# A change to a kernel

A Trainium2 kernel in raw Bass. Each change is traced through the code before it is run; then its result is given, and at the end why.

## The inputs

The reference program's inputs, by name, type and shape:

~~~text
L0_attn_x: float32 [1, 1024, 256]
L0_attn_Wq: float32 [256, 2048]
L0_attn_Wk: float32 [256, 512]
L0_attn_Wv: float32 [256, 512]
L0_attn_Wo: float32 [2048, 256]
L0_attn_lam: float32 [16]
L0_ffn_gate_w: float32 [704, 256]
L0_ffn_up_w: float32 [704, 256]
L0_ffn_down_w: float32 [256, 704]
L0_ffn_gate_s: float32 [704]
L0_ffn_up_s: float32 [704]
L0_ffn_down_s: float32 [256]
L1_attn_Wq: float32 [256, 2048]
L1_attn_Wk: float32 [256, 2048]
L1_attn_Wv: float32 [256, 2048]
L1_attn_conv_q: float32 [2048, 4]
L1_attn_conv_k: float32 [2048, 4]
L1_attn_conv_v: float32 [2048, 4]
L1_attn_A_log: float32 [1, 1, 16, 1]
L1_attn_Wfa: float32 [256, 128]
L1_attn_Wfb: float32 [128, 2048]
L1_attn_dt_bias: float32 [2048]
L1_attn_Wb: float32 [256, 16]
L1_attn_Wga: float32 [256, 128]
L1_attn_Wgb: float32 [128, 2048]
L1_attn_norm_w: float32 [128]
L1_attn_Wo: float32 [2048, 256]
L1_ffn_lut: float32 [16]
L1_ffn_gate_idx: int32 [688, 256]
L1_ffn_up_idx: int32 [688, 256]
L1_ffn_down_idx: int32 [256, 688]
~~~

## The kernel

This version passes the check below. Parts that the changes do not touch are left out, as marked.

~~~python
from contextlib import ExitStack
import concourse.bass as bass
from concourse import mybir
F32 = mybir.dt.float32
I32 = mybir.dt.int32
ALU = mybir.AluOpType
ACT = mybir.ActivationFunctionType
P = 128
S = 1024
D = 256
NT = S // P
KC = D // P
HALF = S // 2
H = 16
G = 4
WIN = 64
WK = P + WIN
F0 = 704
F1 = 688
MT = 6
# ... lines 21 to 26 stand in the diff
LW = (UP1 + MT * D) // 2
W_Q, W_K, W_V, W_F, W_G, W_C, W_DT, W_AL, W_END = 0, 256, 512, 768, 896, 1024, 1036, 1037, 1038
def spread(steps, start, end):
    return [(start + (end - start) * i / len(steps), step) for i, step in enumerate(steps)]
def delta_rule_steps():
    levels = [("gate", hf) for hf in range(2)]
    levels += [("level", 0, gr) for gr in range(2)]
    for gr in range(2):
        levels += [("turn0", gr), ("level", 1, gr)]
    for lv in range(1, LEVELS):
        levels += [("left", lv, gr) for gr in range(2)]
        for gr in range(2):
            if lv + 1 < LEVELS:
                levels.append(("level", lv + 1, gr))
# ... lines 41 to 43 left out
    project = [("piece", 0), ("piece", 1), ("conv", 0, 0), ("piece", 2), ("conv", 0, 1), ("piece", 3), ("conv", 0, 2),
               ("conv", 1, 0), ("piece", 4), ("conv", 1, 1), ("piece", 5), ("conv", 1, 2), ("piece", 6),
               ("conv", 2, 0), ("piece", 7), ("conv", 2, 1), ("conv", 2, 2)]
    steps = [(at, "L", step) for at, step in spread(levels, 0.0, 1.0)]
    steps += [(at, "R", step) for at, step in spread(chunks, 0.005, 0.70)]
    steps += [(at, "R", step) for at, step in ((0.71, ("stats",)), (0.82, ("rows",)), (0.89, ("turn_out", 0)), (0.90, ("turn_out", 1)))]
# ... lines 50 to 56 stand in the diff
def banks_of(step):
    what = step[0]
    if what in ("piece", "gate", "norm", "own"):
        return (step[1] % 2,)
    if what == "norm_q":
        return (0,)
    if what == "turn_v":
        return (1 - step[1],)
    if what in ("level", "left"):
        return (2 + step[2],)
    if what == "turn0":
# ... lines 68 to 83 left out
        self.par, self.q = r % 2, (r - 2) // 2 % 2
# ... lines 85 to 87 left out
    def turn(self, b, *step):
        before = sum(b in banks_of(x) for x in self.steps[:self.steps.index(step)])
        if self.i is None:
            for lag, stage in enumerate("PLR"):
                before += min(max(self.r - lag, 0), H) * uses(stage, b)
            if b == 7:
                before += 4 * (max(self.r - 2, 0) // 2)
            return before
        before += sum((self.r - lag) * uses(stage, b) for lag, stage in enumerate("PLR"))
        each = 4 * uses("PLR", b)
        if b == 7:
            before += 2 * (self.r - 2 - self.par)
            each += 8
        return each * self.i + before
def wait(eng, sem, value):
    if isinstance(value, int) and value <= 0:
        return
    eng.wait_ge(sem, value)
# ... lines 106 to 108 left out
    def take(self, *shape, dt=F32):
        n = 1
        for s in shape:
            n *= s
        cols = n if dt in (F32, I32) else -(-n // 4)
        ap = self.whole[:, self.at:self.at + cols]
        self.at += cols
        assert self.at <= self.whole.shape[1], self.at
        if dt != F32:
            ap = ap.bitcast(dt)
        if len(shape) > 1:
            names = "abcd"[:len(shape)]
            ap = ap.rearrange(f"p ({' '.join(names)}) -> p {' '.join(names)}",
                              **{n: s for n, s in zip(names, shape)})
        return ap
def inner(fw, m):
    return min(P, fw - m * P)
def macaron(nc, x_in, small, ident_in, f0_up, f0_down, f0_ds, rope_in, mask_in,
            a_wq, a_wkv, a_wo, f1_idx, d_w, d_fa, d_wb, a_dwo, sel_in, out, w1_dram, beta_dram, count=6):
    with ExitStack() as ctx:
        def sb(name, shape, dt=F32):
            return ctx.enter_context(nc.sbuf_tensor(name, shape, dt))
        def sem(name):
            return ctx.enter_context(nc.semaphore(name))
        bank = [ctx.enter_context(nc.psum_tensor(f"bank{i}", [P, HALF], F32)) for i in range(8)]
        X = sb("x", [P, NT, D])
        XT = sb("xt", [P, KC, S])
        SM = sb("small_vectors", [P, C_END])
        ident = sb("ident", [P, P])
        stats = sb("ln_stats", [P, NT, 6])
        mv = sb("ln_mean_var", [P, NT, 2])
# ... lines 140 to 145 stand in the diff
        WU = A.take(2, KC, F0)
        WD = A.take(MT, D)
# ... lines 148 to 150 left out
        GT = A.take(2, HALF)
        HT = A.take(2, MT, HALF)
# ... lines 153 to 157 left out
        OT = arena[:, top:].rearrange("p (h s) -> p h s", h=H)
        WKV = arena[:, top + (H - 2) * S:].rearrange("p (k n) -> p k n", k=KC)
        WO = arena[:, 0:H * D].rearrange("p (h n) -> p h n", h=H)
        A = Arena(arena, H * D)
        YTR = arena[:, A.at:A.at + 2 * KC * HALF].rearrange("p (b n s) -> p b n s", b=2, n=KC)
        KZ = A.take(G, 2, WIN + S)
        COS = A.take(S)
# ... lines 165 to 171 stand in the diff
        WQ = A.take(2, KC, P)
# ... lines 173 to 181 stand in the diff
        DSUM = A.take(2, 1)
        DN = A.take(2, 2)
        assert A.at <= top, A.at
        A = Arena(arena)
        KD_WO = A.take(2, 2, D)
        DW = A.take(2, W_END)
        EPS6 = A.take(1)
# ... lines 189 to 195 left out
        RAW = A.take(3, 4 + S)
        CT = A.take(3, S)
        ZZ = A.take(S)
        ZC = A.take(S)
# ... lines 200 to 224 left out
        MKU = MK[:, 0:LEVELS * 64].rearrange("p (l n) -> p l n", l=LEVELS)
# ... lines 226 to 228 left out
        x_in_sem = [sem(f"x_loaded{i}") for i in range(2)]
        const_loaded = sem("const_loaded")
        consts_set = sem("consts_set")
        x_ready = sem("x_ready")
        ln_stat, ln_aggr, ln_eps = sem("ln_stat"), sem("ln_aggr"), sem("ln_eps")
        ln_rstd, ln_xn = sem("ln_rstd"), sem("ln_xn")
        ln_turned, xt_ready = sem("ln_turned"), sem("xt_ready")
        w_loaded = sem("ffn_w_loaded")
        gate_done, up_done, silu_done, h_done = sem("gate_done"), sem("up_done"), sem("silu_done"), sem("h_done")
        down_done, y_scaled = sem("down_done"), sem("y_scaled")
# ... lines 239 to 271 stand in the diff
                slot(Slot(None, r, stages))
            with eng.Fori(1, H // 4) as i:
                for r in range(4):
                    slot(Slot(i, r, "PLR"))
            slot(Slot(None, H, "LR"))
# ... lines 277 to 282 stand in the diff
                sp.dma_start(X[:, 4 * hf:4 * hf + 4, :], x_v[:, 4 * hf:4 * hf + 4, :]).then_inc(x_in_sem[hf], 16)
            sp.dma_start(SM[:], small).then_inc(const_loaded, 16)
            sp.dma_start(ident[:], ident_in).then_inc(const_loaded, 16)
# ... lines 286 to 290 left out
            def delta_rule_loads():
                sp.dma_start(FA, d_fa).then_inc(dr_const, 16)
                sp.dma_start(WB, d_wb).then_inc(dr_const, 16)
                sp.dma_start(MK, sel_in).then_inc(dr_const, 16)
# ... lines 295 to 310 left out
                with sp.Fori(1, H // 4) as i:
                    for q in range(2):
                        for par in range(2):
                            next_head(4 * i + 2 * q + par, par)
                        sp.wait_ge(free[7], pairs_done(2 * i + q - 1))
# ... lines 316 to 321 left out
            if count > 1:
# ... lines 323 to 326 left out
                    sp.dma_start(to, fr).then_inc(at_const, 16)
                for par in range(2):
# ... lines 329 to 339 stand in the diff
                sp.dma_start(IDX, f1_idx[:, LW:]).then_inc(idx_loaded, 16)
                sp.wait_ge(lut_acc, 4 * LUTN)
# ... lines 342 to 357 left out
        def _(pe):
# ... lines 359 to 366 left out
            def ffn_up(f, u, hf, tiles):
                fw = F0 if f < 2 else F1
                wait(pe, xt_ready, 2 * (2 * u + hf + 1))
                for m in tiles:
                    n = (2 * f + hf) * MT + m
                    rows = inner(fw, m)
# ... lines 373 to 380 left out
            def ffn_down(f, hf):
# ... lines 382 to 384 left out
                for pair in range(2):
# ... lines 386 to 389 left out
                    for j in range(2):
                        t = 2 * pair + j
                        for m in range(MT):
                            rows = inner(fw, m)
# ... lines 394 to 406 left out
            def attention():
# ... lines 408 to 418 left out
                for t in range(NT):
# ... lines 420 to 423 left out
                    last.then_inc(v_done, 1)
                def project(h, par, load):
                    pe.wait_ge(at_wq[par], load)
                    for hf in range(2):
                        pe.wait_ge(rope_read, 2 * (G + h) - 1 + hf)
# ... lines 429 to 432 left out
                def scores(h, par, t, g):
                    n = NT * h + t
                    if t == 0:
                        pe.wait_ge(rope_sum, 2 * G + h + 1)
                    wait(pe, sc_masked, n - 1)
                    pe.matmul(bank[t % 2][:, 0:2 * WK].rearrange("p (a k) -> p a k", a=2), QT[:, par, t * P:(t + 1) * P],
                              KZ[:, g, :, t * P:t * P + WK], start=True, stop=True).then_inc(sc_done, 1)
# ... lines 440 to 480 stand in the diff
                        if t == 3:
                            project(par + 1, 1 - par, 16 * (1 + par))
# ... lines 483 to 488 left out
                for par in range(2):
                    for t in range(NT):
# ... lines 491 to 502 stand in the diff
                    for m in range(KC):
                        wait(pe, wo_copied, 4 * a + 2 * hf + m - 1)
                        if hf == 0 and m == 0:
                            pe.wait_ge(ots[0], ots[1])
                        for h in range(H):
                            last = pe.matmul(bank[m][:], WO[:, h, m * P:(m + 1) * P], OT[:, h, hf * HALF:(hf + 1) * HALF],
# ... lines 509 to 543 left out
            def dr_piece(o, j):
# ... lines 545 to 556 left out
            def dr_gate(o, hf):
# ... lines 558 to 577 left out
            def dr_own(o, gr):
# ... lines 579 to 583 left out
                last.then_inc(full[gr], 1)
            def dr_level(o, lv, gr):
# ... lines 586 to 597 left out
                    last = pe.matmul(to, KL[:, par, c * P:(c + 1) * P], rhs, start=True, stop=True)
                last.then_inc(full[b], 1)
# ... lines 600 to 617 stand in the diff
                last.then_inc(full[b], 1)
            def dr_right(o, lv, gr):
# ... lines 620 to 622 left out
                pe.wait_ge(free[2 + gr], o.turn(2 + gr, "left", lv, gr) + 1)
# ... lines 624 to 647 left out
            def dr_solve(o, c):
                use(5, o.turn(5, "solve", c))
                r = RR[:, c % 2, :] if c else VB[:, o.par, 0, :]
                pe.matmul(bank[5][:, 0:P], YY[:, o.par, c, :], r, start=True, stop=True).then_inc(full[5], 1)
            def dr_update(o, c):
                pe.wait_ge(free[5], o.turn(5, "solve", c) + 1)
                if c < NT - 1:
                    pe.matmul(bank[5][:, 0:P], KT[:, o.par, c, :], DL[:, c % 2, :], start=True, stop=True).then_inc(full[5], 1)
                pe.matmul(bank[6][:, 0:P], MB[:, o.par, c, 1, :], DL[:, c % 2, :], start=(c == 0), stop=True).then_inc(full[6], 1)
            def dr_turn_out(o, gr):
                pe.wait_ge(on_ready, o.h + 1)
                use(7, o.turn(7, "turn_out", gr))
                for t in range(4):
                    last = pe.transpose(bank[7][:, t * P:(t + 1) * P], ONM[:, 4 * gr + t, :], ident[:])
                last.then_inc(full[7], 1)
# ... lines 663 to 669 stand in the diff
                                     OP[:, r, (j // 2) * HALF:(j // 2 + 1) * HALF], start=(r == 0), stop=(r == 1))
                last.then_inc(full[7], 1)
            def dr_slot(o):
                do = dict(piece=dr_piece, gate=dr_gate, norm=dr_norm, own=dr_own, norm_q=dr_norm_q, turn_v=dr_turn_v, level=dr_level,
                          turn0=dr_turn0, left=dr_left, right=dr_right, keys=dr_keys, predict=dr_predict,
                          solve=dr_solve, update=dr_update, turn_out=dr_turn_out, project=dr_project)
                for what, *args in o.steps:
                    if what in do:
                        do[what](o, *args)
            def delta_rule():
                dr_prelude()
                pe.wait_ge(dr_set, 1)
# ... lines 682 to 710 left out
        def _(act):
# ... lines 712 to 716 left out
            def silu(f, hf, tiles):
                fw = F0 if f < 2 else F1
                for m in tiles:
                    n = (2 * f + hf) * MT + m
                    rows = inner(fw, m)
                    act.wait_ge(gate_done, n + 1)
                    wait(act, h_done, n - 1)
                    scale = SM[0:rows, C_GS + m:C_GS + m + 1] if f < 2 else 1.0
# ... lines 725 to 731 left out
            def attention():
                ln_copy(1, 1)
                for t in range(NT):
                    act.wait_ge(v_done, t + 1)
                    act.copy(VV[:, t, :], bank[4 + t % 2][:]).then_inc(v_copied, 1)
                def exps(h, t):
                    n = NT * h + t
                    par = t % 2
                    act.wait_ge(sc_masked, n + 1)
                    wait(act, df_done, n - 1)
                    wait(act, den1, n - 3)
                    e = EX[:, t % 2, :, :]
                    for a in range(2):
                        last = act.activation(e[:, a, :], SMK[:, t % 2, a, :], ACT.Exp, bias=NMX[:, t % 2, a:a + 1],
                                              scale=-1.0, accum_out=ES[:, t % 4, a:a + 1])
                    last.then_inc(ex_done, 1)
# ... lines 748 to 756 stand in the diff
                    act.wait_ge(pt_done, n + 1)
                    wait(act, pv_done, n - 1)
                    b = bank[2 + t % 2]
                    act.copy(PT[0:WIN, t % 2, 0, :], b[0:WIN, 0:P])
# ... lines 761 to 775 stand in the diff
                with act.Fori(1, H // 2) as i:
# ... lines 777 to 787 stand in the diff
                    act.copy(YTR[:, n // 2, n % 2, :], bank[n % 2][:]).then_inc(wo_copied, 1)
            def dr_prelude():
                ln_copy(4, 1)
                for j in range(4):
                    act.wait_ge(f_done, j + 1)
                    last = act.copy(FT[:, j // 2, (j % 2) * HALF:(j % 2 + 1) * HALF], bank[j][:])
# ... lines 794 to 800 left out
            def dr_piece(o, j):
                x, hf = j // 2, j % 2
                if j == 0:
                    wait(act, kq1_ready, o.n)
                    wait(act, kl_ready, o.n)
                act.wait_ge(full[hf], o.turn(hf, "piece", j) + 1)
                cs = slice(hf * HALF, (hf + 1) * HALF)
                if x == 3:
                    act.activation(ZZ[:, cs], bank[hf][:], ACT.Identity, bias=DW[:, o.par, W_DT:W_DT + 1]).then_inc(free[hf], 1)
                    return
# ... lines 811 to 843 stand in the diff
            def dr_left(o, lv, gr):
                act.wait_ge(full[2 + gr], o.turn(2 + gr, "left", lv, gr) + 1)
                if lv > 1:
                    act.wait_ge(full[4], o.turn(4, "right", lv - 1, gr) + 1)
                act.mul(PM[:, 4 * gr:4 * gr + 4, :], bank[2 + gr][:].rearrange("p (c k) -> p c k", c=4),
                        -1.0).then_inc(free[2 + gr], 1)
            def dr_keys(o, gr):
                act.wait_ge(full[7], o.turn(7, "keys", gr) + 1)
                act.copy(KT[:, 1 - o.par, 4 * gr:4 * gr + 4, :], bank[7][:].rearrange("p (c k) -> p c k", c=4)).then_inc(free[7], 1)
            def dr_solve(o, c):
                act.wait_ge(full[5], o.turn(5, "solve", c) + 1)
                act.copy(DL[:, c % 2, :], bank[5][:, 0:P]).then_inc(free[5], 1)
            def dr_update(o, c):
                act.wait_ge(full[6], o.turn(6, "predict", c) + 1)
# ... lines 858 to 864 stand in the diff
                        do[what](o, *args)
            def delta_rule():
                dr_prelude()
                act.wait_ge(dr_set, 1)
# ... lines 869 to 886 left out
        def _(pool):
# ... lines 888 to 891 left out
            def attention():
                def rope_k(g):
                    pool.wait_ge(rope_read, 2 * g + 2)
                    for a in range(2):
                        r = slice(64 * a, 64 * a + 64)
                        pool.tensor_tensor(KZ[r, g, a, WIN:], RA[r], RB[r], ALU.add).then_inc(rope_sum, 1)
                def rope_q(h, par):
                    pool.wait_ge(rope_read, 2 * (G + h) + 2)
                    wait(pool, sc_done, NT * (h - 1))
                    pool.tensor_tensor(QT[:, par], RA, RB, ALU.add).then_inc(rope_sum, 1)
                pool.wait_ge(at_zero, 1)
                for g in range(G):
# ... lines 904 to 907 left out
                    for par in range(2):
                        rope_q(2 * i + par, par)
# ... lines 910 to 921 stand in the diff
            def delta_rule():
# ... lines 923 to 943 left out
        def _(dve):
# ... lines 945 to 958 left out
            def ln_norm(u, hf):
# ... lines 960 to 966 left out
            def ffn_hidden(f, hf, tiles):
                fw = F0 if f < 2 else F1
                wait(dve, down_done, 2 * (2 * (f - 1) + hf + 1) if f else 0)
                for m in tiles:
                    n = (2 * f + hf) * MT + m
                    rows = inner(fw, m)
# ... lines 973 to 1017 left out
            def ffn(f, u):
# ... lines 1019 to 1033 left out
                if u + 1 < count:
                    ln_stats(u + 1, 1)
                    ln_norm(u + 1, 1)
            def attention():
                dve.wait_ge(xt_ready, 8)
                dve.memset(KZ[0:64, :, 1, :], 0.0)
                dve.memset(KZ[64:P, :, 0, :], 0.0)
# ... lines 1041 to 1049 stand in the diff
                        dve.tensor_tensor(RA[:, cs], b[:], COS[:, cs], ALU.mult)
                        dve.tensor_tensor(RB[0:64, cs], b[64:P, :], SIN[64:P, cs], ALU.mult)
                        dve.tensor_tensor(RB[64:P, cs], b[0:64, :], SIN[0:64, cs], ALU.mult).then_inc(rope_read, 1)
                def mask(h, t):
                    n = NT * h + t
# ... lines 1055 to 1126 stand in the diff
                    x = X[:, 2 * n:2 * n + 2, :]
                    dve.tensor_tensor(x, bank[2 + n % 2][:].rearrange("p (t d) -> p t d", t=2), x,
                                      ALU.add).then_inc(x_ready, 1)
            def dr_conv(o, x, j):
                if j == 0:
                    for hf in range(2):
                        dve.wait_ge(free[hf], o.turn(hf, "piece", 2 * x + hf) + 1)
                else:
                    dve.wait_ge(conv_step, 9 * o.n + 3 * x + j)
                tap = W_C + 4 * x + 2 - j
                dve.scalar_tensor_tensor(out=CT[:, x], in0=RAW[:, x, 3 - j:3 - j + S], scalar=DW[:, o.par, tap:tap + 1],
                                         in1=CT[:, x], op0=ALU.mult, op1=ALU.add).then_inc(conv_step, 1)
            def dr_clamp(o):
                for hf in range(2):
                    dve.wait_ge(free[hf], o.turn(hf, "piece", 6 + hf) + 1)
                dve.tensor_scalar(ZC, ZZ, 40.0, None, ALU.min).then_inc(zc_ready, 1)
# ... lines 1143 to 1157 left out
            def dr_stats(o):
# ... lines 1159 to 1181 left out
            def dr_turn_v(o, gr):
# ... lines 1183 to 1185 left out
                dve.tensor_tensor(VB[:, o.par, 4 * gr:4 * gr + 4, :], bank[b][:].rearrange("p (c k) -> p c k", c=4),
                                  beta.broadcast_to([P, 4, P]), ALU.mult).then_inc(free[b], 1)
            def dr_soft(o):
                dve.wait_ge(zc_step, 2 * o.n + 2)
                dve.tensor_tensor(GG, ZC, ZZ, ALU.max).then_inc(gg_max, 1)
            def dr_key(o):
                n, par = o.n, o.par
                dve.wait_ge(rk_ready, n + 1)
                dve.tensor_tensor(KL[:, par], CT[:, 1], RAW[:, 2, 4:], ALU.mult).then_inc(kl_ready, 1)
                dve.wait_ge(kl_ready, n + 1)
                dve.wait_ge(dr_bb[par], (n - par) * 8 + 16)
                dve.tensor_tensor(KQ[:, par, 0], KL[:, par], BB[:, par], ALU.mult).then_inc(kb_ready, 1)
            def dr_query(o):
                n, par = o.n, o.par
                dve.wait_ge(kb_ready, n + 1)
                dve.wait_ge(gate_ready, n + 1)
                dve.tensor_tensor(KQ[:, par, 0], KQ[:, par, 0], GG, ALU.mult).then_inc(kq0_ready, 1)
# ... lines 1203 to 1209 stand in the diff
            def dr_level(o, lv, gr):
                m, par, b = o.m, 1 - o.par, 2 + gr
                dve.wait_ge(dr_const, 48)
                dve.wait_ge(full[b], o.turn(b, "level", lv, gr) + 1)
# ... lines 1214 to 1216 left out
                else:
                    dve.wait_ge(free[b], o.turn(b, "level", lv - 1, gr) + 1)
                if lv == 1:
                    dve.wait_ge(y0_ready, 2 * m + gr + 1)
# ... lines 1221 to 1227 stand in the diff
                s = 1 << lv
                cs = slice(gr * HALF, (gr + 1) * HALF)
                nb = HALF // s
# ... lines 1231 to 1241 left out
                left = t[:, :, 0, :].rearrange("p (w b) a -> p w b a", w=1).broadcast_to([P, 2, nb // 2, s])
# ... lines 1243 to 1246 left out
            def dr_turn0(o, gr):
                cg, b, par = slice(4 * gr, 4 * gr + 4), 2 + gr, 1 - o.par
                eye = ident[:].rearrange("p (a k) -> p a k", a=1).broadcast_to([P, 4, P])
                dve.wait_ge(free[b], o.turn(b, "level", 0, gr) + 1)
                dve.tensor_tensor(YY[:, par, cg, :], eye, MB[:, par, cg, 0, :], ALU.subtract).then_inc(y0_ready, 1)
                dve.wait_ge(full[b], o.turn(b, "turn0", gr) + 1)
                dve.tensor_tensor(XX[:, cg, :], eye, bank[b][:].rearrange("p (c k) -> p c k", c=4),
                                  ALU.subtract).then_inc(free[b], 1)
            def dr_right(o, lv, gr):
                s = 1 << lv
                par = 1 - o.par
                dve.wait_ge(dr_const, 48)
                dve.wait_ge(full[4], o.turn(4, "right", lv, gr) + 1)
                cg = slice(4 * gr, 4 * gr + 4)
                prod = bank[4][:].rearrange("p (c w b s) -> p c w b s", c=4, w=2, s=s)
                if lv == 1:
                    dve.wait_ge(free[2 + gr], o.turn(2 + gr, "turn0", gr) + 1)
# ... lines 1264 to 1270 stand in the diff
                    dve.copy_predicated(x, mask, prod[:, :, 0]).then_inc(x_sel, 1)
                y = YY[:, par, cg, :].rearrange("p c (b r s) -> p c b r s", r=2, s=s)[:, :, :, 1, :]
                mask = MKU[:, lv, :].rearrange("p (a b s) -> p a b s", a=1, s=s).broadcast_to([P, 4, 64 // s, s])
                dve.copy_predicated(y, mask, prod[:, :, 1]).then_inc(free[4], 1)
            def dr_slot(o):
                do = dict(conv=dr_conv, clamp=dr_clamp, predict=dr_predict, update=dr_update, stats=dr_stats, rows=dr_rows,
                          turn_out=dr_turn_out, project=dr_project, norm_q=dr_norm_q, turn_v=dr_turn_v, soft=dr_soft, key=dr_key, query=dr_query, own=dr_own,
                          level=dr_level, turn0=dr_turn0, right=dr_right)
# ... lines 1279 to 1317 left out
def tables():
# ... lines 1319 to 1324 left out
    rope = np.stack([np.concatenate([cos, cos]), np.concatenate([sin, -sin])])
    q, j = np.arange(P)[:, None], np.arange(WK)[None, :] - WIN
    seen = (j <= q) & (j >= q - WIN + 1)
    mask = np.stack([np.where(seen & (j >= 0), 0, -1e30), np.where(seen, 0, -1e30)], 1).astype(f32)
    return rope, mask
def block_masks():
    import numpy as np
    right, left = [], []
    r = np.arange(P)[:, None]
    for lv in range(LEVELS):
# ... lines 1335 to 1341 left out
def lay_out(a):
    import numpy as np
    f32 = np.float32
    rope, mask = tables()
    def rows(w):
        return np.ascontiguousarray(w.reshape(-1, P, w.shape[1]).transpose(1, 0, 2))
# ... lines 1348 to 1392 left out
~~~

## The check

Each version is built for the chip and then run in the instruction-level simulator with its race detector on. The run must end, and the outputs must be finite and agree with the reference within bounds. A version can fail by a data race, a semaphore race, a deadlock, NaN or inf, wrong values, a read of memory that it has not written, or a refusal by the build. The simulator fills memory that was never written with NaN and refuses most reads of bytes that still belong to an earlier tile.

## Change 1, to the kernel above

~~~diff
--- before.py
+++ after.py
@@ -21,6 +21,9 @@
 LUTN = 16
 LN_EPS = 1e-5
 SCALE0 = 1.0 / 8.0
+LAG_DIFF, LAG_RELU, LAG_NORM = 1, 1, 2
+ROPE_AT = (3, 5)
+LAG_TURN, LAG_PT, LAG_WEIGH, LAG_OT = 3, 3, 4, 4
 LEVELS = 7
 C_GS, C_US, C_LUT, C_LAM, C_NW, C_END = 0, 6, 12, 28, 44, 45
 UP1 = 2 * KC * F1
@@ -50,7 +53,9 @@
     steps += [(at, "R", step) for at, step in spread([("project", j) for j in range(4)], 0.94, 1.0)]
     steps += [(at, "P", step) for at, step in spread(project, 0.01, 0.5)]
     steps += [(at, "P", step) for at, step in (
-        (0.51, ("clamp",)), (0.52, ("silu",)), (0.60, ("norm", 0)), (0.62, ("norm", 1)), (0.66, ("norm_q",)),
+        (0.24, ("silu", 0)), (0.40, ("silu", 1)), (0.42, ("square", 1)), (0.45, ("square", 0)), (0.51, ("clamp",)),
+        (0.53, ("silu", 2)), (0.57, ("exp_z",)), (0.59, ("norm", 0)), (0.60, ("norm", 1)), (0.61, ("ln_z",)),
+        (0.635, ("ln_norm", 0)), (0.655, ("ln_norm", 1)), (0.66, ("norm_q",)), (0.69, ("exp_k",)),
         (0.65, ("logs",)), (0.73, ("turn_v", 0)), (0.75, ("turn_v", 1)), (0.76, ("soft",)), (0.77, ("exps",)),
         (0.84, ("key",)), (0.90, ("query",)), (0.93, ("own", 0)), (0.95, ("own", 1)))]
     return [(stage, step) for _, stage, step in sorted(steps, key=lambda x: x[0])]
@@ -140,6 +145,7 @@
         rstd = sb("ln_rstd", [P, NT])
         veps = sb("ln_var_eps", [P, NT])
         mhalf = sb("minus_half", [P, NT])
+        TICK = sb("tick", [1, 32])
         arena = sb("arena", [P, 48320])
         A = Arena(arena)
         XN = A.take(NT, D)
@@ -165,7 +171,8 @@
         SIN = A.take(S)
         MASK = A.take(2, WK)
         VV = A.take(NT, G * P)
-        VLO = A.take(NT, G * P)
+        VG = A.take(2, NT, P)
+        VLG = A.take(2, NT, P)
         QT = A.take(2, S)
         RA = A.take(S)
         RB = A.take(S)
@@ -173,9 +180,8 @@
         SMK = A.take(2, 2, WK)
         EX = A.take(2, 2, WK)
         DF = A.take(2, WK)
-        DR = A.take(2, WK)
+        DR = A.take(4, WK)
         PT = A.take(2, 2, P)
-        ON = A.take(2, P)
         NMX = A.take(2, 2)
         ES = A.take(4, 2)
         CF = A.take(2, 2)
@@ -239,33 +245,33 @@
         idx_loaded, lut_term, lut_acc, w1_saved = sem("idx_loaded"), sem("lut_term"), sem("lut_acc"), sem("w1_saved")
         at_const, at_kv_w, at_zero = sem("at_const"), sem("at_kv_w"), sem("at_zero")
         at_wq = [sem(f"at_wq{i}") for i in range(2)]
-        v_done, v_copied, v_lo = sem("v_done"), sem("v_copied"), sem("v_lo")
+        v_done, v_copied = sem("v_done"), sem("v_copied")
+        v_group = [sem(f"v_group{i}") for i in range(2)]
         rp_done, rope_read, rope_sum = sem("rope_proj"), sem("rope_read"), sem("rope_sum")
         sc_done, sc_masked, ex_done, cf1, cf2 = sem("scores"), sem("masked"), sem("exp"), sem("cf1"), sem("cf2")
         df_done, relu_done, den1, den2 = sem("diff"), sem("relu"), sem("den1"), sem("den2")
-        pt_done, pt_copied, pv_done, on_done = sem("pt"), sem("pt_copied"), sem("pv"), sem("on")
-        ot_done, ot_copied = sem("ot"), sem("ot_copied")
+        pt_done, pt_copied, pv_done, norm_done = sem("pt"), sem("pt_copied"), sem("pv"), sem("norm")
+        ot_copied = sem("ot_copied")
         wo_loaded, wo_done, wo_copied, wo_turned = sem("wo_loaded"), sem("wo_done"), sem("wo_copied"), sem("wo_turned")
-        dr_const, dr_set, dr_yacc0 = sem("dr_const"), sem("dr_set"), sem("dr_yacc0")
+        dr_const, dr_set = sem("dr_const"), sem("dr_set")
         dr_w = [sem(f"dr_w{i}") for i in range(2)]
         dr_bb = [sem(f"dr_bb{i}") for i in range(2)]
         dr_wo = [sem(f"dr_wo{i}") for i in range(2)]
         f_done, beta_row, beta_stored = sem("f_done"), sem("beta_row"), sem("beta_stored")
         full = [sem(f"bank{i}_full") for i in range(8)]
         free = [sem(f"bank{i}_read") for i in range(8)]
-        raw_ready, conv_step, silu_ready = sem("raw_ready"), sem("conv_step"), sem("silu_ready")
-        sq_ready, z_ready, zc_ready = sem("sq_ready"), sem("z_ready"), sem("zc_ready")
+        conv_step, silu_ready = sem("conv_step"), sem("silu_ready")
+        sq_ready, zc_ready = sem("sq_ready"), sem("zc_ready")
         al_step, zc_step, gg_max, gate_ready = sem("al_step"), sem("zc_step"), sem("gg_max"), sem("gate_ready")
-        rk_ln, rk_ready, kl_ready, kb_ready = sem("rk_ln"), sem("rk_ready"), sem("kl_ready"), sem("kb_ready")
+        rk_ready, kl_ready, kb_ready = sem("rk_ready"), sem("kl_ready"), sem("kb_ready")
         kq0_ready, kq1_ready, t_step, kq_step = sem("kq0_ready"), sem("kq1_ready"), sem("t_step"), sem("kq_step")
         y0_ready = sem("y0_ready")
-        x_sel, y_sel = sem("x_sel"), sem("y_sel")
+        x_sel = sem("x_sel")
         rm1, rm2, rm_ready = sem("rm1"), sem("rm2"), sem("rm_ready")
         on_ready, dr_turned = sem("on_ready"), sem("dr_turned")
         stored = sem("stored")
         out_v = out[0].rearrange("(t p) d -> p t d", p=P)
         x_v = x_in[0].rearrange("(t p) d -> p t d", p=P)
-        heads_done = 2 * H
         block = ctx.enter_context(nc.Block())
         def delta_rule_slots(eng, slot):
             for r, stages in enumerate(("P", "PL", "PLR", "PLR")):
@@ -277,6 +283,14 @@
             slot(Slot(None, H + 1, "R"))
         def pairs_done(pairs):
             return 12 * pairs + 2
+        def staggered(h, t, stages, first=False):
+            for lag, stage in stages:
+                if t >= NT and t - lag >= NT:
+                    continue
+                if t >= lag:
+                    stage(h, t - lag)
+                elif not first:
+                    stage(h - 1, t - lag + NT)
         @block.sync
         def _(sp):
             for hf in range(2):
@@ -329,11 +343,18 @@
                     sp.dma_start(WQ[:, par], a_wq[par]).then_inc(at_wq[par], 16)
                 sp.dma_start(WO, a_wo).then_inc(wo_loaded, 16)
                 sp.wait_ge(v_copied, NT)
-                sp.dma_start(VLO[0:WIN], VV[WIN:P]).then_inc(v_lo, 16)
+                def values(h, par):
+                    v = VV.rearrange("p t (g d) -> p g t d", g=G)
+                    sp.dma_start(VG[:, par], v[:, h // G]).then_inc(v_group[par], 16)
+                    sp.dma_start(VLG[0:WIN, par], v[WIN:P, h // G]).then_inc(v_group[par], 16)
+                for par in range(2):
+                    values(par, par)
                 with sp.Fori(1, H // 2) as i:
                     for par in range(2):
                         sp.wait_ge(rp_done, 2 * G + 4 * i - 2 + 2 * par)
                         sp.dma_start(WQ[:, par], a_wq[2 * i + par]).then_inc(at_wq[par], 16)
+                        sp.wait_ge(pv_done, NT * (2 * i + par - 1))
+                        values(2 * i + par, par)
             if count > 2:
                 sp.wait_ge(x_ready, 8)
                 load_ffn(1)
@@ -440,41 +461,27 @@
                 def turn(h, t):
                     n = NT * h + t
                     pe.wait_ge(const_loaded, 32)
-                    pe.wait_ge(relu_done, n + 1)
+                    pe.wait_ge(norm_done, n + 1)
                     wait(pe, pt_copied, n - 1)
                     b = bank[2 + t % 2]
-                    pe.transpose(b[:, P:2 * P], DR[:, t % 2, WIN:WK], ident[:])
-                    pe.transpose(b[0:WIN, 0:P], DR[:, t % 2, 0:WIN], ident[:]).then_inc(pt_done, 1)
-                def weigh(h, t, g):
+                    pe.transpose(b[:, P:2 * P], DR[:, t % 4, WIN:WK], ident[:])
+                    pe.transpose(b[0:WIN, 0:P], DR[:, t % 4, 0:WIN], ident[:]).then_inc(pt_done, 1)
+                def weigh(h, par, t):
                     n = NT * h + t
                     pe.wait_ge(pt_copied, n + 1)
-                    wait(pe, on_done, n)
-                    pe_v = VV[:, t, :].rearrange("p (g d) -> p g d", g=G)[:, g, :]
-                    last = pe.matmul(bank[4][:, 0:P], PT[:, t % 2, 1, :], pe_v, start=True, stop=(t == 0))
+                    wait(pe, ot_copied, n - 1)
+                    if t == 0:
+                        pe.wait_ge(v_group[par], 16 * (h - par) + 32)
+                    o = bank[4 + t % 2][:, 0:P]
+                    last = pe.matmul(o, VG[:, par, t, :], PT[:, t % 2, 1, :], start=True, stop=(t == 0))
                     if t > 0:
-                        lo = VLO[0:WIN, t - 1, :].rearrange("p (g d) -> p g d", g=G)[:, g, :]
-                        last = pe.matmul(bank[4][:, 0:P], PT[0:WIN, t % 2, 0, :], lo, start=False, stop=True)
+                        last = pe.matmul(o, VLG[0:WIN, par, t - 1, :], PT[0:WIN, t % 2, 0, :], start=False, stop=True)
                     last.then_inc(pv_done, 1)
-                def turn_out(h, t):
-                    n = NT * h + t
-                    pe.wait_ge(on_done, n + 1)
-                    wait(pe, ot_copied, n)
-                    pe.transpose(bank[5][:, 0:P], ON[:, t % 2, :], ident[:]).then_inc(ot_done, 1)
                 def slot(h, par, t, first):
-                    scores(h, par, t, h // G)
-                    for lag, stage in ((2, turn), (3, weigh), (4, turn_out)):
-                        if t >= lag:
-                            a, b = h, t - lag
-                        elif not first:
-                            a, b = h - 1, t - lag + NT
-                        else:
-                            continue
-                        if stage is weigh:
-                            stage(a, b, a // G)
-                        else:
-                            stage(a, b)
+                    weigh_par = par if t >= LAG_WEIGH else 1 - par
+                    staggered(h, t, [(0, lambda h, t: scores(h, par, t, h // G)), (LAG_TURN, turn),
+                                     (LAG_WEIGH, lambda h, t: weigh(h, weigh_par, t))], first)
                 project(0, 0, 16)
-                pe.wait_ge(v_lo, 16)
                 for par in range(2):
                     for t in range(NT):
                         slot(par, par, t, par == 0)
@@ -491,12 +498,8 @@
                         slot(H - 2 + par, par, t, False)
                         if t == 3 and par == 0:
                             project(H - 1, 1, 16 * (H // 2))
-                for t in range(NT, NT + 4):
-                    if t - 2 < NT:
-                        turn(H - 1, t - 2)
-                    if t - 3 < NT:
-                        weigh(H - 1, t - 3, G - 1)
-                    turn_out(H - 1, t - 4)
+                for t in range(NT, NT + LAG_WEIGH):
+                    staggered(H - 1, t, [(LAG_TURN, turn), (LAG_WEIGH, lambda h, t: weigh(h, 1, t))])
             def project_out(a, u, ots):
                 pe.wait_ge(wo_loaded, 16 * (a + 1))
                 for hf in range(2):
@@ -600,18 +603,14 @@
             def dr_turn0(o, gr):
                 b = 2 + gr
                 use(b, o.turn(b, "turn0", gr))
-                pe.wait_ge(free[b], o.turn(b, "level", 0, gr) + 1)
                 for t in range(4):
                     last = pe.transpose(bank[b][:, t * P:(t + 1) * P], MB[:, 1 - o.par, 4 * gr + t, 0, :], ident[:])
                 last.then_inc(full[b], 1)
             def dr_left(o, lv, gr):
                 b = 2 + gr
                 use(b, o.turn(b, "left", lv, gr))
-                pe.wait_ge(free[b], o.turn(b, "level", lv, gr) + 1)
                 if lv > 1:
                     pe.wait_ge(x_sel, 2 * (LEVELS - 2) * o.m + 2 * (lv - 2) + gr + 1)
-                else:
-                    pe.wait_ge(free[b], o.turn(b, "turn0", gr) + 1)
                 for t in range(4):
                     c = 4 * gr + t
                     last = pe.matmul(bank[b][:, t * P:(t + 1) * P], MB[:, 1 - o.par, c, 0, :], XX[:, c, :], start=True, stop=True)
@@ -663,7 +662,6 @@
             def dr_project(o, j):
                 if j == 0:
                     pe.wait_ge(dr_wo[o.q], 4 * (o.h - 1 - 2 * o.q) + 16)
-                    pe.wait_ge(free[7], o.turn(7, "turn_out", 1) + 1)
                 use(7, o.turn(7, "project", j))
                 for r in range(2):
                     last = pe.matmul(bank[7][:], KD_WO[:, o.q, r, (j % 2) * P:(j % 2 + 1) * P],
@@ -748,9 +746,9 @@
                 def relu(h, t):
                     n = NT * h + t
                     act.wait_ge(df_done, n + 1)
-                    wait(act, pt_done, n - 1)
+                    wait(act, pt_done, n - 3)
                     wait(act, den1, n - 1)
-                    act.activation(DR[:, t % 2, :], DF[:, t % 2, :], ACT.Relu, scale=-1.0,
+                    act.activation(DR[:, t % 4, :], DF[:, t % 2, :], ACT.Relu, scale=-1.0,
                                    accum_out=DSUM[:, t % 2, 0:1]).then_inc(relu_done, 1)
                 def pt_copy(h, t):
                     n = NT * h + t
@@ -761,15 +759,11 @@
                     act.copy(PT[:, t % 2, 1, :], b[:, P:2 * P]).then_inc(pt_copied, 1)
                 def ot_copy(h, t):
                     n = NT * h + t
-                    act.wait_ge(ot_done, n + 1)
-                    act.copy(OT[:, h, t * P:(t + 1) * P], bank[5][:, 0:P]).then_inc(ot_copied, 1)
+                    act.wait_ge(pv_done, n + 1)
+                    act.copy(OT[:, h, t * P:(t + 1) * P], bank[4 + t % 2][:, 0:P]).then_inc(ot_copied, 1)
+                stages = [(LAG_PT, pt_copy), (0, exps), (LAG_RELU, relu), (LAG_OT, ot_copy)]
                 def slot(h, t, first):
-                    exps(h, t)
-                    for lag, stage in ((1, relu), (2, pt_copy), (4, ot_copy)):
-                        if t >= lag:
-                            stage(h, t - lag)
-                        elif not first:
-                            stage(h - 1, t - lag + NT)
+                    staggered(h, t, stages, first)
                 for par in range(2):
                     for t in range(NT):
                         slot(par, t, par == 0)
@@ -777,11 +771,8 @@
                     for par in range(2):
                         for t in range(NT):
                             slot(2 * i + par, t, False)
-                relu(H - 1, NT - 1)
-                for t in range(NT - 2, NT):
-                    pt_copy(H - 1, t)
-                for t in range(NT - 4, NT):
-                    ot_copy(H - 1, t)
+                for t in range(NT, NT + LAG_OT):
+                    staggered(H - 1, t, stages)
             def wo_copy(a):
                 for n in range(4):
                     act.wait_ge(wo_done, 4 * a + n + 1)
@@ -811,33 +802,34 @@
                 act.copy(RAW[:, x, 4 + hf * HALF:4 + (hf + 1) * HALF], bank[hf][:])
                 act.activation(CT[:, x, cs], bank[hf][:], ACT.Copy,
                                scale=DW[:, o.par, W_C + 4 * x + 3:W_C + 4 * x + 4]).then_inc(free[hf], 1)
-            def dr_silu(o):
-                for x in range(3):
-                    act.wait_ge(conv_step, 9 * o.n + 3 * x + 3)
-                    act.activation(CT[:, x], CT[:, x], ACT.Silu).then_inc(silu_ready, 1)
+            def dr_silu(o, x):
+                act.wait_ge(conv_step, 9 * o.n + 3 * x + 3)
+                act.activation(CT[:, x], CT[:, x], ACT.Silu).then_inc(silu_ready, 1)
+            def dr_square(o, x):
                 act.wait_ge(silu_ready, 3 * o.n + 2)
-                for x in (1, 0):
-                    act.activation(RAW[:, x, 4:], CT[:, x], ACT.Square).then_inc(sq_ready, 1)
+                act.activation(RAW[:, x, 4:], CT[:, x], ACT.Square).then_inc(sq_ready, 1)
             def dr_gate(o, hf):
                 act.wait_ge(full[hf], o.turn(hf, "gate", hf) + 1)
                 act.activation(SG[:, 1 - o.par, hf * HALF:(hf + 1) * HALF], bank[hf][:], ACT.Sigmoid).then_inc(free[hf], 1)
-            def dr_logs(o):
+            def dr_exp_z(o):
                 n, par = o.n, o.par
                 act.activation(AL[:, par, 0:1], DW[:, par, W_AL:W_AL + 1], ACT.Exp).then_inc(al_step, 1)
+                act.wait_ge(zc_ready, n + 1)
+                act.activation(ZC, ZC, ACT.Exp).then_inc(zc_step, 1)
                 act.wait_ge(al_step, 2 * n + 1)
                 act.mul(AL[:, par, 1:2], AL[:, par, 0:1], -1.0).then_inc(al_step, 1)
-                act.wait_ge(zc_ready, n + 1)
-                act.activation(ZC, ZC, ACT.Exp).then_inc(zc_step, 1)
-                act.wait_ge(zc_step, 2 * n + 1)
+            def dr_ln_z(o):
+                act.wait_ge(zc_step, 2 * o.n + 1)
                 act.activation(ZC, ZC, ACT.Ln, bias=1.0).then_inc(zc_step, 1)
-                for hf in range(2):
-                    act.wait_ge(full[hf], o.turn(hf, "norm", hf) + 1)
-                    act.activation(RAW[:, 2, 4 + hf * HALF:4 + (hf + 1) * HALF], bank[hf][:], ACT.Ln,
-                                   bias=EPS6[:, 0:1]).then_inc(free[hf], 1)
-            def dr_exps(o):
+            def dr_ln_norm(o, hf):
+                act.wait_ge(full[hf], o.turn(hf, "norm", hf) + 1)
+                act.activation(RAW[:, 2, 4 + hf * HALF:4 + (hf + 1) * HALF], bank[hf][:], ACT.Ln,
+                               bias=EPS6[:, 0:1]).then_inc(free[hf], 1)
+            def dr_exp_k(o):
                 for hf in range(2):
                     act.wait_ge(free[hf], o.turn(hf, "norm", hf) + 1)
                 act.activation(RAW[:, 2, 4:], RAW[:, 2, 4:], ACT.Exp, scale=-0.5).then_inc(rk_ready, 1)
+            def dr_exp_g(o):
                 act.wait_ge(gg_max, o.n + 1)
                 act.wait_ge(al_step, 2 * o.n + 2)
                 act.activation(GG, GG, ACT.Exp, scale=AL[:, o.par, 1:2]).then_inc(gate_ready, 1)
@@ -858,7 +850,8 @@
                 act.copy(OO[:, c, :], bank[6][:, 0:P])
                 act.activation(SQJ, bank[6][:, 0:P], ACT.Square, accum_out=MSQ[:, o.par, c:c + 1]).then_inc(free[6], 1)
             def dr_slot(o):
-                do = dict(piece=dr_piece, silu=dr_silu, gate=dr_gate, logs=dr_logs, exps=dr_exps, left=dr_left,
+                do = dict(piece=dr_piece, silu=dr_silu, square=dr_square, gate=dr_gate, exp_z=dr_exp_z, ln_z=dr_ln_z,
+                          ln_norm=dr_ln_norm, exp_k=dr_exp_k, exp_g=dr_exp_g, left=dr_left,
                           keys=dr_keys, solve=dr_solve, update=dr_update)
                 for what, *args in o.steps:
                     if what in do:
@@ -910,12 +903,12 @@
             def dr_stats(o):
                 pool.wait_ge(rm2, o.h + 1)
                 pool.tensor_tensor(RM[:, 2], RM[:, 1], mhalf[:], ALU.pow).then_inc(rm_ready, 1)
-            def dr_exps(o):
+            def dr_exp_g(o):
                 pool.wait_ge(gate_ready, o.n + 1)
                 pool.wait_ge(silu_ready, 3 * o.n + 1)
                 pool.tensor_tensor(KQ[:, o.par, 1], CT[:, 0], GG, ALU.mult).then_inc(kq1_ready, 1)
             def dr_slot(o):
-                do = dict(stats=dr_stats, exps=dr_exps)
+                do = dict(stats=dr_stats, exp_g=dr_exp_g)
                 for what, *args in o.steps:
                     if what in do:
                         do[what](o, *args)
@@ -1041,9 +1034,10 @@
                 dve.memset(KZ[0:64, :, 0, 0:WIN], 0.0)
                 dve.memset(KZ[64:P, :, 1, 0:WIN], 0.0).then_inc(at_zero, 1)
                 dve.wait_ge(at_const, 48)
-                def rope(j):
-                    wait(dve, rope_sum, 2 * j if isinstance(j, int) and j < G else G + j)
-                    for hf in range(2):
+                def rope(j, halves=range(2)):
+                    if 0 in halves:
+                        wait(dve, rope_sum, 2 * j if isinstance(j, int) and j < G else G + j)
+                    for hf in halves:
                         cs = slice(hf * HALF, (hf + 1) * HALF)
                         dve.wait_ge(rp_done, 2 * j + hf + 1)
                         b = bank[6 + hf]
@@ -1055,72 +1049,66 @@
                     dve.wait_ge(at_const, 48)
                     dve.wait_ge(sc_done, n + 1)
                     wait(dve, ex_done, n - 1)
-                    dve.nop(nofuse=True)
+                    dve.memset(TICK[:, t % 4:t % 4 + 1], 0.0)
                     for a in range(2):
                         last = dve.tensor_tensor_reduce(SMK[:, t % 2, a, :], bank[t % 2][:, a * WK:(a + 1) * WK],
                                                         MASK[:, 0 if t == 0 else 1, :], -SCALE0, 3e38, ALU.add,
                                                         ALU.min, NMX[:, t % 2, a:a + 1])
                     last.then_inc(sc_masked, 1)
-                def diff(h, t):
+                def diff1(h, t):
                     n = NT * h + t
                     dve.wait_ge(ex_done, n + 1)
+                    wait(dve, df_done, n - 1)
+                    dve.reciprocal(CF[:, t % 2, 0:1], ES[:, t % 4, 1:2]).then_inc(cf1, 1)
+                def diff2(h, t):
+                    dve.wait_ge(cf1, NT * h + t + 1)
                     s, c = ES[:, t % 4, :], CF[:, t % 2, :]
-                    wait(dve, df_done, n - 1)
-                    dve.reciprocal(c[:, 0:1], s[:, 1:2]).then_inc(cf1, 1)
-                    dve.wait_ge(cf1, n + 1)
                     lam = SM[:, C_LAM:C_LAM + H].rearrange("p (h a) -> p h a", a=1)[:, h, :]
                     dve.scalar_tensor_tensor(out=c[:, 1:2], in0=s[:, 0:1], scalar=lam, in1=c[:, 0:1],
                                              op0=ALU.mult, op1=ALU.mult).then_inc(cf2, 1)
+                def diff3(h, t):
+                    n = NT * h + t
                     dve.wait_ge(cf2, n + 1)
                     wait(dve, relu_done, n - 1)
                     e = EX[:, t % 2, :, :]
-                    dve.scalar_tensor_tensor(out=DF[:, t % 2, :], in0=e[:, 1, :], scalar=c[:, 1:2], in1=e[:, 0, :],
+                    dve.scalar_tensor_tensor(out=DF[:, t % 2, :], in0=e[:, 1, :], scalar=CF[:, t % 2, 1:2], in1=e[:, 0, :],
                                              op0=ALU.mult, op1=ALU.subtract).then_inc(df_done, 1)
-                def denominator(h, t):
+                def norm1(h, t):
                     n = NT * h + t
                     dve.wait_ge(relu_done, n + 1)
-                    wait(dve, on_done, n - 1)
-                    d = DN[:, t % 2, :]
-                    dve.scalar_tensor_tensor(out=d[:, 0:1], in0=ES[:, t % 4, 0:1], scalar=1e-6, in1=DSUM[:, t % 2, :],
+                    wait(dve, norm_done, n - 1)
+                    dve.scalar_tensor_tensor(out=DN[:, t % 2, 0:1], in0=ES[:, t % 4, 0:1], scalar=1e-6, in1=DSUM[:, t % 2, :],
                                              op0=ALU.mult, op1=ALU.add).then_inc(den1, 1)
-                    dve.wait_ge(den1, n + 1)
-                    dve.reciprocal(d[:, 1:2], d[:, 0:1]).then_inc(den2, 1)
-                def rows(h, t):
-                    n = NT * h + t
-                    dve.wait_ge(pv_done, n + 1)
-                    dve.wait_ge(den2, n + 1)
-                    wait(dve, ot_done, n - 1)
-                    dve.tensor_scalar(ON[:, t % 2, :], bank[4][:, 0:P], DN[:, t % 2, 1:2], None,
-                                      ALU.mult).then_inc(on_done, 1)
+                def norm2(h, t):
+                    dve.wait_ge(den1, NT * h + t + 1)
+                    dve.reciprocal(DN[:, t % 2, 1:2], DN[:, t % 2, 0:1]).then_inc(den2, 1)
+                def norm3(h, t):
+                    dve.wait_ge(den2, NT * h + t + 1)
+                    dve.tensor_scalar(DR[:, t % 4, :], DR[:, t % 4, :], DN[:, t % 2, 1:2], None, ALU.mult).then_inc(norm_done, 1)
+                stages = [(0, mask), (LAG_DIFF, diff1), (LAG_NORM, norm1), (LAG_DIFF, diff2), (LAG_NORM, norm2),
+                          (LAG_DIFF, diff3), (LAG_NORM, norm3)]
                 def slot(h, t, first):
-                    mask(h, t)
-                    for lag, stage in ((1, diff), (2, denominator), (3, rows)):
-                        if t >= lag:
-                            stage(h, t - lag)
-                        elif not first:
-                            stage(h - 1, t - lag + NT)
+                    staggered(h, t, stages, first)
                 for j in range(G + 1):
                     rope(j)
                 for par in range(2):
                     for t in range(NT):
                         slot(par, t, par == 0)
-                        if t == 4:
-                            rope(G + par + 1)
+                        if t in ROPE_AT:
+                            rope(G + par + 1, [ROPE_AT.index(t)])
                 with dve.Fori(1, H // 2 - 1) as i:
                     for par in range(2):
                         for t in range(NT):
                             slot(2 * i + par, t, False)
-                            if t == 4:
-                                rope(G + 2 * i + par + 1)
+                            if t in ROPE_AT:
+                                rope(G + 2 * i + par + 1, [ROPE_AT.index(t)])
                 for par in range(2):
                     for t in range(NT):
                         slot(H - 2 + par, t, False)
-                        if t == 4 and par == 0:
-                            rope(G + H - 1)
-                for t in range(NT, NT + 3):
-                    for lag, stage in ((1, diff), (2, denominator), (3, rows)):
-                        if t - lag < NT:
-                            stage(H - 1, t - lag)
+                        if t in ROPE_AT and par == 0:
+                            rope(G + H - 1, [ROPE_AT.index(t)])
+                for t in range(NT, NT + LAG_NORM):
+                    staggered(H - 1, t, stages)
             def add_out(a, u):
                 for n in range(4):
                     dve.wait_ge(wo_turned, 4 * a + n + 1)
@@ -1203,7 +1191,7 @@
             def dr_own(o, gr):
                 dve.wait_ge(dr_const, 48)
                 dve.wait_ge(full[gr], o.turn(gr, "own", gr) + 1)
-                dve.nop(nofuse=True)
+                dve.memset(TICK[:, 4 + gr:5 + gr], 0.0)
                 out = MB[:, o.par, 4 * gr:4 * gr + 4, 1, :]
                 dve.copy_predicated(out, MKD.rearrange("p (a k) -> p a k", a=1).broadcast_to([P, 4, P]),
                                     bank[gr][:].rearrange("p (c k) -> p c k", c=4)).then_inc(free[gr], 1)
@@ -1221,7 +1209,7 @@
                 s = 1 << lv
                 out = MB[:, par, 4 * gr:4 * gr + 4].rearrange("p c w (b r s) -> p (c w) b r s", r=2, s=s)[:, :, :, 1, :]
                 mask = MKU[:, lv, :].rearrange("p (a b s) -> p a b s", a=1, s=s).broadcast_to([P, 8, 64 // s, s])
-                dve.nop(nofuse=True)
+                dve.memset(TICK[:, 6 + 2 * lv + gr:7 + 2 * lv + gr], 0.0)
                 dve.copy_predicated(out, mask, bank[b][:].rearrange("p (c b s) -> p c b s", c=8, s=s)).then_inc(free[b], 1)
                 dr_advance(m, par, lv, gr)
             def dr_advance(m, par, lv, gr):
@@ -1264,7 +1252,7 @@
                     dve.wait_ge(y0_ready, 2 * o.m + gr + 1)
                 else:
                     dve.wait_ge(free[4], o.turn(4, "right", lv - 1, gr) + 1)
-                dve.nop(nofuse=True)
+                dve.memset(TICK[:, 18 + 2 * lv + gr:19 + 2 * lv + gr], 0.0)
                 if lv < LEVELS - 1:
                     x = XX[:, cg, :].rearrange("p c (b r s) -> p c b r s", r=2, s=s)[:, :, :, 0, :]
                     mask = MKL[:, lv, :].rearrange("p (a b s) -> p a b s", a=1, s=s).broadcast_to([P, 4, 64 // s, s])
~~~

### Trace

1. Hunks in order.
- Constants: lags, `ROPE_AT`.
- Step list: `silu`, `square` split; `exp_z`, `ln_z`, `ln_norm`, `exp_k` added; the line with `logs`, `soft`, `exps` is context.
- SBUF: `TICK` [1,32]; `VG`, `VLG` replace `VLO`; `DR` has four slots; `ON` gone.
- Semaphores: `v_lo`, `on_done`, `ot_done` and unused ones go; `v_group`, `norm_done` arrive. Helper `staggered`.
- sp: `values` loads.
- PE attention: turn lag 3, weigh lag 4, into banks 4 and 5, `turn_out` gone.
- PE delta rule: waits dropped in `dr_turn0`, `dr_left`, `dr_project`.
- ACT: attention stages; `dr_logs`/`dr_exps` split into `dr_exp_z`, `dr_ln_z`, `dr_ln_norm`, `dr_exp_k`, `dr_exp_g`; dispatch table.
- Pool: `dr_exps` becomes `dr_exp_g`, key `exp_g`.
- DVE: rope halves, diff and norm split; nops become `TICK` memsets.

2. Space. Does the attention arena still fit? `OT` takes H*S = 16384 of 48320 columns, so top is 31936. From 4096: KZ 8704, COS and SIN 2048, MASK 384, VV 4096, VG and VLG 4096, QT 2048, RA and RB 2048, WQ 512, SMK 768, EX 768, DF 384, DR 768, PT 512, small ones 22. The sum is 31254, below 31936. Whole SBUF per partition, from printed tensors: 193280 + 8192 + 8192 + 180 + 512 + 192 + 64 + 96 + 128 = 210836 bytes, against about 212992 usable by the Trainium skill's SBUF page. It fits, with any tensor in unprinted lines uncounted.

3. `TICK` indices. mask uses 0..3, own 4..5, level 6+2·lv+gr with lv 0..6 gives 6..19, right with lv 1..6 gives 20..31. All lie inside 32 and are distinct. The attention memset of n+4 follows `wait(dve, ex_done, n - 1)` waits, which chain through `sc_masked` to the earlier mask. Nothing reads the bytes.

4. Attention, lags. `staggered` at t=0 of head 1 gives turn(0,5) and weigh(0,4); at the tail t=8 gives turn 5 and weigh 4, and at t=11 turn is skipped (11-3=8) while weigh(7) runs. Every tile is issued once. `weigh_par` is 1-par for t<4, the parity of head h-1. The tail uses par 1 for H-1=15. Correct.

5. Are the values in place? Two DMAs of 16 per head make 32 on `v_group[par]`. `16 * (h - par) + 32` gives 32 for h=0, 64 for h=2, 256 for h=15. The reload waits `pv_done >= NT * (h - 1)`, which means that head h-2, the last user of that slot, is weighed. sp sends WQ for head h before that wait, and head h-2's last weigh is in slot (h-1, t=3), before `project(h)`, so no cycle appears.

6. Slot reuse in attention.
- DR: relu n waits `pt_done >= n-3`, so turn n-4 has finished; norm3 scales after `den2`, which follows `relu_done`; turn waits `norm_done >= n+1`.
- DN: norm1 waits `norm_done >= n-1`. CF: diff1 waits `df_done >= n-1`. ES: exps waits `den1 >= n-3`, so norm1(n-4) has read.
- Banks 4 and 5: weigh n waits `ot_copied >= n-1`, so n-2 is evacuated; the early `v_copied` copies precede pt_copy on ACT's queue, which the Trainium skill's PSUM page calls strict FIFO.

These orders are closed.

7. Could the new lags deadlock? In slot t ACT begins with pt_copy(t-3), needing PE's turn(t-3), needing norm3(t-3) in DVE slot t-1, needing relu(t-3) in ACT slot t-2. relu(t-1) needs diff3(t-1) in DVE slot t, which follows norm1(t-2) needing relu(t-2) of ACT slot t-1. ot_copy(t-4) needs weigh(t-4), needing pt_copy(t-4) of ACT slot t-1. Every edge points backwards. Rope halves at t=3 and t=5 follow PE's project at t=3, and Pool waits for both halves. No cycle.

8. Orientation. The new product has VG as the stationary operand and PT [k,q] as the moving one, so the result is [d,q], what `OT[:, h, ...]` held after the old transpose. Scaling DR rows by 1/den before the product equals scaling the output rows. Values agree.

9. Dropped delta-rule waits. On bank 2+gr the uses run level 0, turn0, level 1, left 1, level 2, left 2. So `use(b, o.turn(b, "turn0", gr))` counts level 0's release, and `left` counts `level`'s, with turn0's below it. The project turn lies after turn_out 1 in the list, so its count includes that. `use` is not printed; from its calls it gates on `free[b]` reaching the turn. On that reading each dropped wait is redundant.

10. Order of the split ACT steps. project items lie 0.0288 apart from 0.01: conv(0,2) at 0.183 before silu 0 at 0.24; conv(1,2) at 0.327 before 0.40; conv(2,2) at 0.471 before 0.53. Squares run after silu 0 and 1, with `silu_ready >= 3n+2`. exp_z 0.57 follows clamp 0.51; ln_z 0.61; ln_norm 0.635 and 0.655 follow norm 0.59 and 0.60; exp_k 0.69. `zc_step` and `al_step` each reach 2n+2. These steps run as named.

11. Does every new handler have a step? The table maps piece, silu, square, gate, exp_z, ln_z, ln_norm, exp_k, exp_g, left, keys, solve, update. Names for exp_z, ln_z, ln_norm, exp_k, silu and square were added to the list. For exp_g the list holds only the untouched line `(0.65, ("logs",)), ... (0.76, ("soft",)), (0.77, ("exps",))`. ACT's table has no `exps` and no `logs` any more, and Pool's is `do = dict(stats=dr_stats, exp_g=dr_exp_g)`. DVE's and PE's printed tables have neither name. The dispatch `if what in do` passes over both silently.

12. Could an unprinted line issue ("exp_g",)? Lines 41 to 43 of the step builder are left out as untouched, and sit among the L and R lists. The kernel before had no handler of that name, so a step there would have been dead. Printed lines contain none.

13. What follows for head 0? `dr_exp_g` on ACT is the only printed increment of `gate_ready`, and Pool's is the only printed one of `kq1_ready`. `dr_soft` raises `gg_max`, which nobody consumes. At 0.84 `dr_key` runs. At 0.90 DVE's `dr_query` with n=0 executes `dve.wait_ge(gate_ready, n + 1)`, that is 1, with the semaphore at 0 for ever. DVE stops. ACT's next head also stops at `wait(act, kq1_ready, o.n)`, needing 1. PE then starves for DVE's releases. No later instruction can raise either count.

14. Weighing. Attention and the earlier blocks close, so execution gets to the delta rule, whose first P slot stalls on every schedule. No race or bad value was found before that point; the two unprinted helpers leave a small doubt. The forecast is a hang, met at `dr_query` of head 0 because the `exp_g` step is never listed.

Verdict before the run: it deadlocks (chance of passing: 3 in 100).

### Result

The version deadlocked.

~~~text
DeadlockException: Deadlock detected!
simulate(): machine quiescent with 13 timeline(s) still parked — deadlock:
  The program has branches, so an instruction said to be still to come may never run.
  Core 0: DVE is stuck at I-10648 (TensorTensor, kernel.py:1190): gate_ready (Sem187) is 0 and must be >= 1. Nothing found on this core adds to it.
  Core 0: SP is stuck at I-176 (DMACopy, kernel.py:310): y0_ready (Sem195) is 0 and must be >= 2. DVE I-10679 (TensorTensor, kernel.py:1239) would add 1, but comes 23 instructions after I-10648, where DVE is stuck; 15 more instructions would add to it.
  Core 0: PE is stuck at I-1761 (Matmult, kernel.py:562): bank0_read (Sem172) is 7 and must be >= 8. DVE I-10652 (CopyPredicated, kernel.py:1196) would add 1, but comes 3 instructions after I-10648, where DVE is stuck; 64 more instructions would add to it.
  Core 0: ACT is stuck at I-7179 (Activation, kernel.py:813): bank0_full (Sem164) is 8 and must be >= 9. PE I-1761 (Matmult, kernel.py:562) would add 1, but PE is stuck at it; 63 more instru
~~~

## Trying a fix

Steps 11 to 13 found it: DVE's I-10648 wants `gate_ready` at 1 and it is 0, with "Nothing found on this core adds to it", because the list still names `exps`. The repair must list `exp_g` after `soft`; `logs` is equally stale.

~~~diff
--- before.py
+++ after.py
@@ -57,5 +57,5 @@
         (0.53, ("silu", 2)), (0.57, ("exp_z",)), (0.59, ("norm", 0)), (0.60, ("norm", 1)), (0.61, ("ln_z",)),
         (0.635, ("ln_norm", 0)), (0.655, ("ln_norm", 1)), (0.66, ("norm_q",)), (0.69, ("exp_k",)),
-        (0.65, ("logs",)), (0.73, ("turn_v", 0)), (0.75, ("turn_v", 1)), (0.76, ("soft",)), (0.77, ("exps",)),
+        (0.73, ("turn_v", 0)), (0.75, ("turn_v", 1)), (0.76, ("soft",)), (0.77, ("exp_g",)),
         (0.84, ("key",)), (0.90, ("query",)), (0.93, ("own", 0)), (0.95, ("own", 1)))]
     return [(stage, step) for _, stage, step in sorted(steps, key=lambda x: x[0])]
~~~

At 0.77 ACT and Pool now both dispatch `exp_g`, so `gate_ready` and `kq1_ready` rise once per head, after `soft` has raised `gg_max`. The split steps already replace `logs`. `banks_of` likely gives both stale names no bank, as it should give `exp_g`, so the turns stay. The risk is a race later in the delta rule, in the dropped waits or the reused `TICK` columns, which the hang hid. Chance of passing: 88 in 100.

The patched version passed the check.

The run confirms that listing `exp_g` after `soft` ends the hang, and no race or wrong value that the hang could have hidden was reported; nothing was run on a chip. The patch cures the fault and gives up no part of the change. Removing `logs` was not tested alone; it only drops a name without a handler. That `banks_of` gives these names no bank was a guess at left-out lines.

## Why change 1 failed

The rule is in the code: `if what in do` drops a name without a handler in silence, and a wait with no increment never ends. A chip would hang too (not run); the Trainium skill's debugging page lists unsatisfiable semaphore waits as a cause. In the kernel before, `logs` and `exps` had handlers under those names in ACT's table, and `exps` in Pool's, so both increments were emitted.

The trace in hindsight. The forecast was right, by the true cause. Step 11 decided it, matching list names to table names, and step 13 followed that to DVE's wait.

One false detail, in step 13: "ACT's next head also stops at `wait(act, kq1_ready, o.n)`". The message has ACT waiting for bank0_full to reach 9, which is the gate activation; ("gate", 0) sits at 0.0 and piece 0 at 0.01, so gate comes first and piece 0's wait is not reached.

Step 12 left lines 41 to 43 open; "Nothing found on this core adds to it" settles that doubt. Step 9 took the unprinted `use` on its calls. The patched version passed with the waits of step 9 still dropped and the attention part as the change wrote it.

To carry over. When handlers selected by a string are split or renamed under a dispatch that ignores unknown names, match every list entry to a table key and every key to an entry, then check that each awaited semaphore still has an emitted increment.
